# A change to a kernel

A Trainium2 kernel in raw Bass. Each change is traced through the code before it is run; then its result is given, and at the end why.

## The kernel

This version passes the check below.

~~~python
import concourse.bass as bass
from concourse import mybir
from contextlib import ExitStack
F32 = mybir.dt.float32
U32 = mybir.dt.uint32
ALU = mybir.AluOpType
ACT = mybir.ActivationFunctionType
AX_X = mybir.AxisListType.X
P = 128
BANK = 512
QUAD = 32
U_TILES = 3
W_SLOTS = 3
SLOTS = 8
T_LAG = 3
S_LAG = 3
V_LAG = 1
H_LAG = 3
GROUP_LAG = 3
TURN_FROM, TURN_BACK = 11, 6
LATE_UNITS = 14
SHARES = [(0, 1.0, 0.0, 0.0, 0.0), (14, 0.6, 0.28, 0.12, 0.0), (140, 0.52, 0.28, 0.0, 0.2)]
def cut_units(N, E, BB):
    owed = {by: 0.0 for by in "TSVH"}
    units, stretches = [], []
    def add(**d):
        at = [x for x in SHARES if x[0] <= len(units)][-1][1:]
        for by, share in zip("TSVH", at):
            owed[by] += share
        if d["by"] != "C":
            owed[d["by"]] -= 1
        else:
            owed["T"] -= 1
        units.append(dict(d, q=len(stretches) - 1))
    for s in range(2):
        for n in range(N // 2):
            stretches.append({"s": s, "n": n, "first": len(units), "w": 0 if n % 2 == 0 else 3 * E})
            if n % 2:
                add(s=s, n=n, by="C")
            many = n - n % 2
            for m in range(0, many, 4):
                if many - m < 4:
                    add(s=s, n=n, by="T", m=m)
                    continue
                at = [x for x in SHARES if x[0] <= len(units)][-1][1:]
                last = n == N // 2 - 1 and m + 8 > many - 4
                if last or owed["T"] + at[0] >= 1 or at[0] == 1:
                    add(s=s, n=n, by="T", m=m)
                    add(s=s, n=n, by="T", m=m + 2)
                else:
                    for c in range(2):
                        at = [x for x in SHARES if x[0] <= len(units)][-1][1:]
                        by = max([by for by, share in zip("SVH", at[1:]) if share > 0], key=lambda by: owed[by])
                        add(s=s, n=n, by=by, m=m, c=2 * s + c)
            stretches[-1]["end"] = len(units)
    for s in range(2):
        turned = [d for d in units if d["s"] == s and d["by"] in "TC"]
        groups = -(-(len(turned) + E // 8) // (QUAD // 2))
        for x, d in enumerate(turned):
            at = groups * (QUAD // 2) - len(turned) + x
            d["g"], d["r"] = divmod(at, QUAD // 2)
        flat = {}
        for d in units:
            if d["s"] == s and d["by"] not in "TC":
                d["z"] = flat.setdefault((d["n"], d["m"]), 16 * len(flat))
    return units, stretches
def group_counts(units, s):
    turned = 1 + max(d["g"] for d in units if d["s"] == s and d["by"] in "TC")
    flat = max([16 + d["z"] for d in units if d["s"] == s and d["by"] not in "TC"] + [0])
    return turned, flat
def cluster_pairs(n):
    a = 2 * n - 2
    return [((a, a + 1), (a + 1, a + 2)), ((a + 2, a), (a + 3, a)), ((a + 2, a + 3), (a + 3, a + 1))]
def tower_rows(N, E, BB, DC):
    units = cut_units(N, E, BB)[0]
    rows = []
    for s in range(2):
        turned, flat = group_counts(units, s)
        at = [None] * (P * (turned + -(-flat // P)))
        for d in units:
            if d["s"] != s:
                continue
            if d["by"] in "TC":
                tiles = cluster_pairs(d["n"]) if d["by"] == "C" else [
                    tuple((2 * (d["m"] + x) + y, 2 * d["n"] + h) for y in range(2)) for h in range(2) for x in range(2)]
                for t, halves in enumerate(tiles):
                    for y, pair in enumerate(halves):
                        at[d["g"] * P + t * QUAD + 2 * d["r"] + y] = tuple(sorted(pair))
            else:
                for h in range(2):
                    for x in range(8):
                        at[turned * P + d["z"] + 8 * h + x] = (2 * d["m"] + x, 2 * d["n"] + h)
        for x in range(DC):
            assert at[x] is None
            at[x] = x
        rows.append(at)
    return rows
def pairwise_tower_kernel(nc, dense_ctx, ids, tables, param, W_top1, b_top1, W_top2, b_top2, W_top3, out):
    B, N = ids.shape
    E = tables[0].shape[1]
    BB = B // P
    HALVES = 2
    PER = BB // HALVES
    PB = PER * P
    NC = N // 2
    DC = dense_ctx.shape[0] // 2
    H1, H2 = W_top2.shape
    M1, M2 = H1 // P, H2 // P
    ROOMS = 2
    assert 2 * E == P and BB == 4 and 2 * PB == BANK and N % 4 == 0 and DC == QUAD // 2 and M1 == 4 and M2 == 2
    units, stretches = cut_units(N, E, BB)
    NU, NQ = len(units), len(stretches)
    counts = [group_counts(units, s) for s in range(HALVES)]
    G = [t + -(-f // P) for t, f in counts]
    ZF = max(f for t, f in counts)
    def is_turned(u):
        return units[u]["by"] in "TC"
    def done_by(kinds, u):
        return sum(1 for x in units[:u + 1] if x["by"] in kinds)
    def rows_of(s, g):
        return P if g < counts[s][0] else min(P, counts[s][1] - (g - counts[s][0]) * P)
    def members(s, g):
        t = counts[s][0]
        return [u for u in range(NU) if units[u]["s"] == s and
                (units[u]["g"] == g if is_turned(u) else g >= t and units[u]["z"] // P == g - t)]
    def tiles_of(u):
        return range(3 if units[u]["by"] == "C" else 4)
    sum_at = {}
    after = 0
    turned_units = [u for u in range(NU) if is_turned(u)]
    for x, u in enumerate(turned_units):
        d = units[u]
        new = x > 0 and (d["s"], d["g"]) != (units[turned_units[x - 1]]["s"], units[turned_units[x - 1]]["g"])
        after = max(after, u + T_LAG + (GROUP_LAG if new else 0))
        if x + 1 < len(turned_units) and d["s"] == 0:
            after = min(after, NU - 1)
        sum_at.setdefault(after, []).append(u)
    summed_at = {u: at for at, us in sum_at.items() for u in us}
    def group_end(s, g):
        if g < counts[s][0]:
            return max(summed_at[u] for u in members(s, g))
        return max(u + {"S": S_LAG + 4, "V": V_LAG, "H": H_LAG}[units[u]["by"]] for u in members(s, g))
    early = [g for g in range(G[1]) if group_end(1, g) <= NU - LATE_UNITS]
    late = sorted([g for g in range(G[1]) if g not in early], key=lambda g: group_end(1, g))
    assert late[-1] == counts[1][0] - 1
    bank_at = {}
    taken = set()
    def place(u, what, step=1):
        while u in taken:
            u += 1
        taken.add(u)
        bank_at.setdefault(min(u, NU), []).append(what)
        return u + step
    for q in range(1, NQ):
        n = stretches[q]["n"]
        at = stretches[q]["first"]
        if q >= TURN_FROM:
            at = max(at - TURN_BACK, 0)
        if n == 0 and stretches[q]["s"] == 1:
            at = stretches[q + 1]["first"] - TURN_BACK - 2
        if q < TURN_FROM:
            bank_at.setdefault(at, []).append(("x", stretches[q]["s"], n))
            taken.add(at)
        else:
            place(at, ("x", stretches[q]["s"], n))
    after = 0
    for g in sorted(range(counts[0][0], G[0]), key=lambda g: group_end(0, g)):
        after = place(max(after, group_end(0, g) + 1), ("group", 0, g))
    after = max(after, max(group_end(0, g) for g in range(G[0])) + 2)
    for m in range(M1):
        after = place(after, ("layer1", 0, m), 3)
    reload_after = after
    for m in range(M2):
        after = place(after, ("layer2", 0, m), 3)
    after = place(after, ("layer3", 0, 0))
    assert reload_after < min(group_end(1, g) for g in range(G[1]) if g >= ROOMS)
    def room(s, g):
        return g if s == 0 else (G[0] + g) % (max(G) + ROOMS)
    after = 0
    for g in sorted([g for g in early if g >= counts[1][0]], key=lambda g: group_end(1, g)):
        after = place(max(after, group_end(1, g) + 1), ("group", 1, g))
    after = max([after] + [group_end(1, g) + 2 for g in early])
    for m in range(M1):
        after = place(after, ("part", 1, m), 2)
    assert after < NU
    bank_order = [("x", 0, 0)] + [e for u in range(NU + 1) for e in bank_at.get(u, [])]
    bank_count = {e: x + 1 for x, e in enumerate(bank_order)}
    emptied_at = {}
    for s in range(HALVES):
        for g in range(counts[s][0]):
            emptied_at.setdefault(group_end(s, g), []).append((s, g))
    zbank_order = [e for u in range(2 * NU) for e in emptied_at.get(u, [])]
    zbank_count = {e: x + 1 for x, e in enumerate(zbank_order)}
    reduce_at = {}
    for u in range(NU):
        if units[u]["by"] in "VH":
            reduce_at.setdefault(min(u + (V_LAG if units[u]["by"] == "V" else H_LAG), NU - 1), []).append(u)
    with ExitStack() as ctx:
        def sb(name, shape, dt=F32):
            return ctx.enter_context(nc.sbuf_tensor(name, shape, dt))
        def ps(name, shape):
            return ctx.enter_context(nc.psum_tensor(name, shape, F32))
        def sem(name):
            return ctx.enter_context(nc.semaphore(name))
        WIDE = max(x["w"] + (x["n"] - x["n"] % 2) * P for x in stretches)
        rows_id = sb("rows_id", [P, BB, N], ids.dtype)
        emb = sb("emb", [P, BB, N, E])
        xT = sb("xT", [P, HALVES, NC, PB])
        w = sb("w", [P, W_SLOTS, WIDE])
        prod = sb("prod", [P, SLOTS, 2 * BANK])
        z = sb("z", [P, BB, ZF])
        zT = sb("zT", [P, max(G) + ROOMS, PB])
        w1 = sb("w1", [P, max(G), H1])
        w2 = sb("w2", [P, M1, H2])
        w3 = sb("w3", [P, M2])
        b1 = sb("b1", [P, M1])
        b2 = sb("b2", [P, M2])
        dense = sb("dense", [QUAD, B])
        h1 = sb("h1", [P, M1, PB])
        h2 = sb("h2", [P, M2, PB])
        yT = sb("yT", [1, B])
        ident = sb("ident", [P, P])
        sel = sb("sel", [P, 2 * QUAD - 2])
        upsum = [ps(f"upsum{t}", [P, 2, BANK]) for t in range(U_TILES)]
        abank = ps("abank", [P, BANK])
        zbank = ps("zbank", [P, BANK])
        ids_in = sem("ids_in")
        weights_in = sem("weights_in")
        w1_in = sem("w1_in")
        gathered = [[sem(f"gathered{s}_{n}") for n in range(NC)] for s in range(HALVES)]
        w_in = [sem(f"w_in{t}") for t in range(W_SLOTS)]
        ident_zero = sem("ident_zero")
        ident_ready = sem("ident_ready")
        sel_zero = sem("sel_zero")
        sel_ready = sem("sel_ready")
        u_ready = sem("u_ready")
        multiplied = sem("multiplied")
        halved = sem("halved")
        reduced_v = sem("reduced_v")
        reduced_s = sem("reduced_s")
        summed = sem("summed")
        zbank_free = sem("zbank_free")
        abank_full = sem("abank_full")
        abank_free = sem("abank_free")
        l1_done = sem("l1_done")
        h1_ready = sem("h1_ready")
        l2_done = sem("l2_done")
        h2_ready = sem("h2_ready")
        y_done = sem("y_done")
        y_ready = sem("y_ready")
        stored = sem("stored")
        WEIGHTS = 16 * 5
        def slot(u):
            return prod[:, u % SLOTS, :]
        def z_view(u):
            d = units[u]
            return z[:, d["c"], d["z"]:d["z"] + 16]
        block = ctx.enter_context(nc.Block())
        @block.sync
        def _(sp):
            sp.dma_start(rows_id[:], ids.rearrange("(c p) f -> p c f", p=P)).then_inc(ids_in, 16)
            loads = [q for q in range(NQ) if stretches[q]["end"] > stretches[q]["first"]]
            at_param = {}
            at = 0
            for n in range(NC):
                at_param[n] = at
                at += (0 if n % 2 == 0 else 3 * E) + (n - n % 2) * P
            def load(x):
                d = stretches[loads[x]]
                cols = d["w"] + (d["n"] - d["n"] % 2) * P
                if x >= W_SLOTS:
                    sp.wait_ge(u_ready, stretches[loads[x - W_SLOTS]]["end"])
                sp.dma_start(w[:, x % W_SLOTS, 0:cols], param[:, at_param[d["n"]]:at_param[d["n"]] + cols]).then_inc(w_in[x % W_SLOTS], 16)
            for x in range(W_SLOTS):
                load(x)
            sp.dma_start(dense[:], dense_ctx).then_inc(weights_in, 16)
            sp.dma_start(b1[:], b_top1).then_inc(weights_in, 16)
            sp.dma_start(b2[:], b_top2).then_inc(weights_in, 16)
            sp.dma_start(w3[:], W_top3).then_inc(weights_in, 16)
            sp.dma_start(w2[:], W_top2.rearrange("(m p) n -> p m n", p=P)).then_inc(weights_in, 16)
            sp.dma_start(w1[:, 0:G[0], :], W_top1[0][:, 0:G[0], :]).then_inc(w1_in, 16)
            reloaded = False
            for x in range(W_SLOTS, len(loads)):
                if not reloaded and stretches[loads[x - W_SLOTS]]["end"] > reload_after:
                    sp.wait_ge(abank_full, bank_count[("layer1", 0, M1 - 1)])
                    sp.dma_start(w1[:, 0:G[1], :], W_top1[1][:, 0:G[1], :]).then_inc(w1_in, 16)
                    reloaded = True
                load(x)
            assert reloaded
            sp.wait_ge(y_ready, 1)
            sp.dma_start(out.rearrange("b o -> o b"), yT[:]).then_inc(stored, 16)
            sp.wait_ge(stored, 16)
        @block.gpsimd
        def _(pool):
            pool.memset(ident[:], 0.0).then_inc(ident_zero, 1)
            pool.wait_ge(ident_zero, 1)
            pool.affine_select(out=ident[:], in_=ident[:], compare_op=ALU.not_equal, fill=1.0, base=0,
                               pattern=[[-1, P]], channel_multiplier=1).then_inc(ident_ready, 1)
            pool.wait_ge(ids_in, 16)
            for s in range(HALVES):
                for n in range(NC):
                    for f in (2 * n, 2 * n + 1):
                        for c in range(s * PER, (s + 1) * PER):
                            pool.indirect_dma_start(
                                emb[:, c, f, :], None, tables[f],
                                bass.IndirectOffsetOnAxis(ap=rows_id[:, c, f:f + 1].bitcast(U32), axis=0),
                            ).then_inc(gathered[s][n], 16)
            for u in range(NU):
                if units[u]["by"] == "H":
                    pool.wait_ge(multiplied, u + 1)
                    p = slot(u).rearrange("p (q h f) -> p q h f", h=2, f=E // 2)
                    pool.tensor_tensor(p[:, :, 0, :], p[:, :, 0, :], p[:, :, 1, :], ALU.add).then_inc(halved, 1)
        @block.tensor
        def _(pe):
            pe.wait_ge(ident_ready, 1)
            events = [0]
            opened = {}
            def take_abank():
                if events[0]:
                    pe.wait_ge(abank_free, events[0])
                events[0] += 1
            def turn_x(s, n):
                pe.wait_ge(gathered[s][n], 16 * 2 * PER)
                take_abank()
                for c in range(PER):
                    last = pe.transpose(abank[:, c * P:(c + 1) * P],
                                        emb[:, s * PER + c, 2 * n:2 * n + 2, :].rearrange("p i e -> p (i e)"), ident[:])
                last.then_inc(abank_full, 1)
            def turn_group(s, g):
                us = members(s, g)
                for kinds, done in (("VH", reduced_v), ("S", reduced_s)):
                    mine = [u for u in us if units[u]["by"] in kinds]
                    if mine:
                        pe.wait_ge(done, done_by(kinds, mine[-1]))
                take_abank()
                at = (g - counts[s][0]) * P
                for c in range(PER):
                    last = pe.transpose(abank[0:rows_of(s, g), c * P:(c + 1) * P],
                                        z[:, s * PER + c, at:at + rows_of(s, g)], ident[:])
                last.then_inc(abank_full, 1)
            def layer1(to, s, m, groups, start, stop):
                for g in groups:
                    last = pe.matmul(to, w1[0:rows_of(s, g), g, m * P:(m + 1) * P], zT[0:rows_of(s, g), room(s, g), :],
                                     start=start and g == groups[0], stop=stop and g == groups[-1])
                return last
            def fill_abank(what, s, m):
                if what == "x":
                    turn_x(s, m)
                    return
                if what == "group":
                    turn_group(s, m)
                    return
                take_abank()
                to = abank[:, 0:PB]
                if what in ("layer1", "part") and m == 0:
                    pe.wait_ge(weights_in, WEIGHTS)
                    pe.wait_ge(w1_in, 16 * (s + 1))
                    groups = early if what == "part" else list(range(G[s]))
                    pe.wait_ge(zbank_free, max(zbank_count[(s, g)] for g in groups if g < counts[s][0]))
                if what == "layer1":
                    last = layer1(to, s, m, list(range(G[s])), True, True)
                if what == "part":
                    last = layer1(to, s, m, early, True, True)
                if what == "layer2":
                    for x in range(M1):
                        last = pe.matmul(to, w2[:, x, m * P:(m + 1) * P], h1[:, x, :], start=(x == 0), stop=(x == M1 - 1))
                if what == "layer3":
                    for x in range(M2):
                        last = pe.matmul(abank[0:1, 0:PB], w3[:, x:x + 1], h2[:, x, :], start=(x == 0), stop=(x == M2 - 1))
                last.then_inc(abank_full, 1)
            def sum_unit(u):
                d = units[u]
                s, g = d["s"], d["g"]
                pe.wait_ge(multiplied, u + 1)
                mine = [x for x in members(s, g)]
                first = {t: [x for x in mine if t in tiles_of(x)][0] for t in range(4)}
                final = {t: [x for x in mine if t in tiles_of(x)][-1] for t in range(4)}
                if u == mine[0]:
                    if zbank_count[(s, g)] > 1:
                        pe.wait_ge(zbank_free, zbank_count[(s, g)] - 1)
                    else:
                        pe.wait_ge(sel_ready, 1)
                    if g == 0:
                        pe.wait_ge(weights_in, WEIGHTS)
                        pe.matmul(zbank[0:QUAD, 0:PB], ident[0:QUAD, 0:QUAD], dense[:, s * PB:(s + 1) * PB], start=True, stop=False)
                for t in tiles_of(u):
                    last = pe.matmul(zbank[t * QUAD:(t + 1) * QUAD, 0:PB], sel[:, QUAD - 2 - 2 * d["r"]:2 * QUAD - 2 - 2 * d["r"]],
                                     slot(u)[:, t * PB:(t + 1) * PB], start=(u == first[t] and not (g == 0 and t == 0)),
                                     stop=(u == final[t]))
                last.then_inc(summed, 1)
            def cluster(u):
                d = units[u]
                s, n = d["s"], d["n"]
                t = upsum[u % U_TILES]
                lo, hi = slice(0, E), slice(E, 2 * E)
                ws = w[:, x_load % W_SLOTS, :]
                pe.matmul(t[:, 0, PB:2 * PB], ws[lo, E:3 * E], xT[lo, s, n - 1, :], start=True, stop=True)
                pe.matmul(t[0:E, 1, 0:PB], ws[hi, E:2 * E], xT[hi, s, n, :], start=True, stop=True)
                pe.matmul(t[E:2 * E, 0, 0:PB], ws[lo, 0:E], xT[lo, s, n, :], start=True, stop=True)
                pe.matmul(t[E:2 * E, 1, 0:PB], ws[hi, 2 * E:3 * E], xT[hi, s, n - 1, :], start=True, stop=True)
                return pe.matmul(t[0:E, 0, 0:PB], ws[hi, 0:E], xT[hi, s, n - 1, :], start=True, stop=True)
            x_load = -1
            turn_x(0, 0)
            for u in range(NU):
                d = units[u]
                for what, s, m in bank_at.get(u, []):
                    fill_abank(what, s, m)
                s, n = d["s"], d["n"]
                if u == stretches[d["q"]]["first"]:
                    x_load += 1
                    pe.wait_ge(abank_free, bank_count[("x", s, n)])
                    pe.wait_ge(w_in[x_load % W_SLOTS], 16 * (x_load // W_SLOTS + 1))
                if u >= U_TILES:
                    pe.wait_ge(multiplied, u - U_TILES + 1)
                if d["by"] == "C":
                    last = cluster(u)
                else:
                    base = stretches[d["q"]]["w"] + d["m"] * P
                    many = 2 if d["by"] == "T" else 1
                    for x in range(many):
                        for h in range(2):
                            rows = slice(h * E, (h + 1) * E)
                            if d["by"] == "T":
                                last = pe.matmul(upsum[u % U_TILES][:, h, x * PB:(x + 1) * PB],
                                                 w[rows, x_load % W_SLOTS, base + x * P:base + (x + 1) * P], xT[rows, s, n, :],
                                                 start=True, stop=True)
                            else:
                                at = (d["c"] - s * PER) * P
                                last = pe.matmul(upsum[u % U_TILES][:, h, :], xT[rows, s, n, at:at + P],
                                                 w[rows, x_load % W_SLOTS, base:base + BANK], start=True, stop=True)
                last.then_inc(u_ready, 1)
                for x in sum_at.get(u, []):
                    sum_unit(x)
            s = HALVES - 1
            homes = [(abank[:, 0:PB], None)] + [(upsum[x % U_TILES][:, h, 0:PB], x) for x, h in ((NU - 3, 0), (NU - 3, 1), (NU - 2, 0))]
            pe.wait_ge(abank_free, events[0])
            def lay_out(m):
                to, x = homes[m]
                if x is not None:
                    pe.wait_ge(multiplied, x + 1)
                pe.matmul(to, ident[:], h1[:, m, :], start=True, stop=False)
            flat_late = [g for g in late if g >= counts[s][0]]
            for g in flat_late:
                turn_group(s, g)
            if flat_late:
                pe.wait_ge(abank_free, events[0])
            rest = [x for at in sorted(sum_at) if at >= NU for x in sum_at[at]]
            for x in rest[:-1]:
                sum_unit(x)
            for m in range(M1):
                lay_out(m)
            sum_unit(rest[-1])
            pe.wait_ge(zbank_free, len(zbank_order))
            for m in range(M1):
                layer1(homes[m][0], s, m, late, False, True).then_inc(l1_done, 1)
            last_tile = upsum[(NU - 1) % U_TILES]
            for m in range(M1):
                pe.wait_ge(h1_ready, m + 1)
                for x in range(M2):
                    last = pe.matmul(last_tile[:, x, 0:PB], w2[:, m, x * P:(x + 1) * P], h1[:, m, :],
                                     start=(m == 0), stop=(m == M1 - 1))
                    if m == M1 - 1:
                        last.then_inc(l2_done, 1)
            for x in range(M2):
                pe.wait_ge(h2_ready, x + 1)
                last = pe.matmul(zbank[0:1, 0:PB], w3[:, x:x + 1], h2[:, x, :], start=(x == 0), stop=(x == M2 - 1))
            last.then_inc(y_done, 1)
        @block.vector
        def _(dve):
            dve.memset(sel[:], 0.0).then_inc(sel_zero, 1)
            dve.wait_ge(sel_zero, 1)
            dve.memset(sel[0:E, QUAD - 2:QUAD - 1], 1.0)
            dve.memset(sel[E:2 * E, QUAD - 1:QUAD], 1.0).then_inc(sel_ready, 1)
            def reduce(u):
                if units[u]["by"] == "H":
                    dve.wait_ge(halved, done_by("H", u))
                    v = slot(u).rearrange("p (q h f) -> p q h f", h=2, f=E // 2)[:, :, 0, :]
                else:
                    dve.wait_ge(multiplied, u + 1)
                    v = slot(u).rearrange("p (q f) -> p q f", f=E)
                dve.tensor_reduce(z_view(u), v, AX_X, ALU.add).then_inc(reduced_v, 1)
            for u in range(NU):
                d = units[u]
                s, n = d["s"], d["n"]
                if u >= SLOTS:
                    x = u - SLOTS
                    by = units[x]["by"]
                    if by in "TC":
                        dve.wait_ge(summed, done_by("TC", x))
                    elif by == "S":
                        dve.wait_ge(reduced_s, done_by("S", x))
                    else:
                        dve.wait_ge(reduced_v, done_by("VH", x))
                dve.wait_ge(u_ready, u + 1)
                t = upsum[u % U_TILES]
                to = slot(u)
                if d["by"] == "C":
                    dve.tensor_tensor(to[:, 0:2 * PB], t[:, 0, :], xT[:, s, n - 1:n + 1, :].rearrange("p m b -> p (m b)"), ALU.mult)
                    dve.tensor_tensor(to[:, 2 * PB:3 * PB], t[:, 1, 0:PB], xT[:, s, n, :], ALU.mult).then_inc(multiplied, 1)
                else:
                    if d["by"] == "T":
                        f = xT[:, s:s + 1, d["m"]:d["m"] + 2, :].rearrange("p s m b -> p s (m b)")
                    else:
                        f = emb[:, d["c"]:d["c"] + 1, 2 * d["m"]:2 * d["m"] + 8, :].rearrange("p c j f -> p c (j f)")
                    dve.tensor_tensor(to.rearrange("p (h q) -> p h q", h=2), t[:], f.broadcast_to([P, 2, BANK]),
                                      ALU.mult).then_inc(multiplied, 1)
                for x in reduce_at.get(u, []):
                    reduce(x)
        @block.scalar
        def _(act):
            events = [0]
            emptied = [0]
            def empty_abank(what, s, m):
                events[0] += 1
                act.wait_ge(abank_full, events[0])
                if what == "x":
                    act.activation(xT[:, s, m, :], abank[:, 0:PB], ACT.Copy).then_inc(abank_free, 1)
                if what == "group":
                    act.activation(zT[0:rows_of(s, m), room(s, m), :], abank[0:rows_of(s, m), 0:PB], ACT.Copy).then_inc(abank_free, 1)
                if what == "part":
                    act.activation(h1[:, m, :], abank[:, 0:PB], ACT.Identity, bias=b1[:, m:m + 1]).then_inc(abank_free, 1)
                if what == "layer1":
                    act.activation(h1[:, m, :], abank[:, 0:PB], ACT.Relu, bias=b1[:, m:m + 1]).then_inc(abank_free, 1)
                if what == "layer2":
                    act.activation(h2[:, m, :], abank[:, 0:PB], ACT.Relu, bias=b2[:, m:m + 1]).then_inc(abank_free, 1)
                if what == "layer3":
                    act.activation(yT[:, s * PB:(s + 1) * PB], abank[0:1, 0:PB], ACT.Copy).then_inc(abank_free, 1)
            def empty_zbank(s, g):
                emptied[0] += 1
                act.wait_ge(summed, done_by("TC", members(s, g)[-1]))
                act.activation(zT[:, room(s, g), :], zbank[:, 0:PB], ACT.Copy).then_inc(zbank_free, 1)
            def reduce(u):
                ring = slot(u)
                act.wait_ge(multiplied, u + 1)
                for x in range(16):
                    last = act.activation(ring[:, x * E:(x + 1) * E], ring[:, x * E:(x + 1) * E], ACT.Copy,
                                          accum_out=z_view(u)[:, x:x + 1])
                last.then_inc(reduced_s, 1)
            empty_abank("x", 0, 0)
            for u in range(NU + S_LAG):
                for what, s, m in bank_at.get(u, []):
                    empty_abank(what, s, m)
                for s, g in emptied_at.get(u, []):
                    if u < NU:
                        empty_zbank(s, g)
                if u >= S_LAG and units[u - S_LAG]["by"] == "S":
                    reduce(u - S_LAG)
            s = HALVES - 1
            for g in [g for g in late if g >= counts[s][0]]:
                empty_abank("group", s, g)
            empty_zbank(s, counts[s][0] - 1)
            homes = [abank[:, 0:PB]] + [upsum[x % U_TILES][:, h, 0:PB] for x, h in ((NU - 3, 0), (NU - 3, 1), (NU - 2, 0))]
            for m in range(M1):
                act.wait_ge(l1_done, m + 1)
                act.activation(h1[:, m, :], homes[m], ACT.Relu).then_inc(h1_ready, 1)
            for x in range(M2):
                act.wait_ge(l2_done, x + 1)
                act.activation(h2[:, x, :], upsum[(NU - 1) % U_TILES][:, x, 0:PB], ACT.Relu, bias=b2[:, x:x + 1]).then_inc(h2_ready, 1)
            act.wait_ge(y_done, 1)
            act.activation(yT[:, s * PB:(s + 1) * PB], zbank[0:1, 0:PB], ACT.Copy).then_inc(y_ready, 1)
def kernel(**inputs):
    import numpy as np
    import concourse.bacc as bacc
    from concourse.bass_utils import run_bass_kernel_spmd
    nc = bacc.Bacc("TRN2", target_bir_lowering=False, num_devices=1)
    arrays = {}
    def give(name, a):
        a = np.ascontiguousarray(a)
        arrays[name] = a
        return nc.dram_tensor(name, a.shape, mybir.dt.from_np(a.dtype), kind="ExternalInput").ap()
    named = {n: give(n, inputs[n]) for n in ("ids", "W_top2")}
    for n in ("b_top1", "b_top2", "W_top3"):
        named[n] = give(n, np.asarray(inputs[n]).reshape(-1, P).T)
    B, N = inputs["ids"].shape
    E = inputs["tbl_0"].shape[1]
    NP = N * (N - 1) // 2
    tables = [give(f"tbl_{f}", inputs[f"tbl_{f}"]) for f in range(N)]
    dense = np.asarray(inputs["dense_ctx"])
    DC = dense.shape[1]
    named["dense_ctx"] = give("dense_ctx", np.concatenate([dense.T, np.zeros_like(dense.T)], axis=0))
    def pair(i, j):
        return i * (N - 1) - i * (i - 1) // 2 + j - i - 1
    w1 = np.asarray(inputs["W_top1"])
    by_half = tower_rows(N, E, B // P, DC)
    groups = max(len(at) for at in by_half) // P
    parts = np.zeros((2, groups * P, w1.shape[1]), w1.dtype)
    for s, at in enumerate(by_half):
        for row, x in enumerate(at):
            if x is not None:
                parts[s, row] = w1[NP + x] if isinstance(x, int) else w1[pair(*x)]
    named["W_top1"] = give("W_top1", parts.reshape(2, groups, P, -1).transpose(0, 2, 1, 3))
    by_f = np.asarray(inputs["L0_rec_param"])
    parts = []
    for n in range(N // 2):
        if n % 2:
            tile = np.zeros((2 * E, 3 * E), by_f.dtype)
            (a0, a1), (b0, b1), (c0, c1) = cluster_pairs(n)
            for (mult, other), rows, cols in ((a0, E, 0), (a1, 0, 0), (b0, 0, E), (b1, 0, 2 * E), (c0, E, E), (c1, E, 2 * E)):
                m = by_f[:, pair(min(mult, other), max(mult, other)), :]
                tile[rows:rows + E, cols:cols + E] = m if other > mult else m.T
            parts.append(tile)
        many = 2 * (n - n % 2)
        part = np.zeros((2, E, many, E), by_f.dtype)
        for h in range(2):
            for j in range(many):
                part[h, :, j, :] = by_f[:, pair(j, 2 * n + h), :]
        parts.append(part.reshape(2 * E, -1))
    param = give("param", np.concatenate(parts, axis=1))
    out = nc.dram_tensor("out", (B, 1), F32, kind="ExternalOutput").ap()
    pairwise_tower_kernel(nc, tables=tables, param=param, out=out, **named)
    r = run_bass_kernel_spmd(nc, [arrays], core_ids=[0])
    return r.results[0]["out"]
~~~

## The check

Each version is built for the chip and then run in the instruction-level simulator with its race detector on. The run must end, and the outputs must be finite and agree with the reference within bounds. A version can fail by a data race, a semaphore race, a deadlock, NaN or inf, wrong values, a read of memory that it has not written, or a refusal by the build. The simulator fills memory that was never written with NaN and refuses most reads of bytes that still belong to an earlier tile.

## Change 1, to the kernel above

~~~diff
--- before.py
+++ after.py
@@ -9,6 +9,7 @@
 P = 128
 BANK = 512
 QUAD = 32
+DENSE = 16
 U_TILES = 3
 W_SLOTS = 3
 SLOTS = 8
@@ -17,12 +18,16 @@
 V_LAG = 1
 H_LAG = 3
 GROUP_LAG = 3
-TURN_FROM, TURN_BACK = 11, 6
+PAIR_LAG = 2
+TURN_FROM, TURN_BACK = 8, 6
+COPIED_BY_SCALAR, EMPTY_BACK = 4, 2
+NO_SCALAR = 12
 LATE_UNITS = 14
-SHARES = [(0, 1.0, 0.0, 0.0, 0.0), (14, 0.6, 0.28, 0.12, 0.0), (140, 0.52, 0.28, 0.0, 0.2)]
+SHARES = [(0, 0.58, 0.32, 0.1, 0.0), (112, 0.4, 0.3, 0.08, 0.22), (130, 0.4, 0.3, 0.0, 0.3)]
 def cut_units(N, E, BB):
     owed = {by: 0.0 for by in "TSVH"}
     units, stretches = [], []
+    total = 2 * sum((n - n % 2 + 2) // 4 * 2 - (n - n % 2) // 2 % 2 + n % 2 for n in range(N // 2))
     def add(**d):
         at = [x for x in SHARES if x[0] <= len(units)][-1][1:]
         for by, share in zip("TSVH", at):
@@ -44,25 +49,27 @@
                     continue
                 at = [x for x in SHARES if x[0] <= len(units)][-1][1:]
                 last = n == N // 2 - 1 and m + 8 > many - 4
-                if last or owed["T"] + at[0] >= 1 or at[0] == 1:
+                if last or owed["T"] + at[0] >= 1:
                     add(s=s, n=n, by="T", m=m)
                     add(s=s, n=n, by="T", m=m + 2)
                 else:
                     for c in range(2):
                         at = [x for x in SHARES if x[0] <= len(units)][-1][1:]
-                        by = max([by for by, share in zip("SVH", at[1:]) if share > 0], key=lambda by: owed[by])
+                        may = [by for by, share in zip("SVH", at[1:]) if share > 0 and (by != "S" or len(units) < total - NO_SCALAR)]
+                        by = max(may, key=lambda by: owed[by])
                         add(s=s, n=n, by=by, m=m, c=2 * s + c)
             stretches[-1]["end"] = len(units)
+    assert len(units) == total
     for s in range(2):
         turned = [d for d in units if d["s"] == s and d["by"] in "TC"]
-        groups = -(-(len(turned) + E // 8) // (QUAD // 2))
+        groups = -(-len(turned) // (QUAD // 2))
         for x, d in enumerate(turned):
             at = groups * (QUAD // 2) - len(turned) + x
             d["g"], d["r"] = divmod(at, QUAD // 2)
         flat = {}
         for d in units:
             if d["s"] == s and d["by"] not in "TC":
-                d["z"] = flat.setdefault((d["n"], d["m"]), 16 * len(flat))
+                d["z"] = flat.setdefault((d["n"], d["m"]), DENSE + 16 * len(flat))
     return units, stretches
 def group_counts(units, s):
     turned = 1 + max(d["g"] for d in units if d["s"] == s and d["by"] in "TC")
@@ -70,8 +77,8 @@
     return turned, flat
 def cluster_pairs(n):
     a = 2 * n - 2
-    return [((a, a + 1), (a + 1, a + 2)), ((a + 2, a), (a + 3, a)), ((a + 2, a + 3), (a + 3, a + 1))]
-def tower_rows(N, E, BB, DC):
+    return [((a, a + 1), (a + 1, a + 2)), ((a + 2, a + 3), (a + 3, a)), ((a + 2, a), (a + 3, a + 1))]
+def tower_rows(N, E, BB):
     units = cut_units(N, E, BB)[0]
     rows = []
     for s in range(2):
@@ -90,9 +97,8 @@
                 for h in range(2):
                     for x in range(8):
                         at[turned * P + d["z"] + 8 * h + x] = (2 * d["m"] + x, 2 * d["n"] + h)
-        for x in range(DC):
-            assert at[x] is None
-            at[x] = x
+        for x in range(DENSE):
+            at[turned * P + x] = x
         rows.append(at)
     return rows
 def pairwise_tower_kernel(nc, dense_ctx, ids, tables, param, W_top1, b_top1, W_top2, b_top2, W_top3, out):
@@ -103,11 +109,10 @@
     PER = BB // HALVES
     PB = PER * P
     NC = N // 2
-    DC = dense_ctx.shape[0] // 2
     H1, H2 = W_top2.shape
     M1, M2 = H1 // P, H2 // P
     ROOMS = 2
-    assert 2 * E == P and BB == 4 and 2 * PB == BANK and N % 4 == 0 and DC == QUAD // 2 and M1 == 4 and M2 == 2
+    assert 2 * E == P and BB == 4 and 2 * PB == BANK and N % 4 == 0 and dense_ctx.shape[1] == DENSE and M1 == 4 and M2 == 2
     units, stretches = cut_units(N, E, BB)
     NU, NQ = len(units), len(stretches)
     counts = [group_counts(units, s) for s in range(HALVES)]
@@ -126,20 +131,28 @@
     def tiles_of(u):
         return range(3 if units[u]["by"] == "C" else 4)
     sum_at = {}
-    after = 0
-    turned_units = [u for u in range(NU) if is_turned(u)]
-    for x, u in enumerate(turned_units):
-        d = units[u]
-        new = x > 0 and (d["s"], d["g"]) != (units[turned_units[x - 1]]["s"], units[turned_units[x - 1]]["g"])
-        after = max(after, u + T_LAG + (GROUP_LAG if new else 0))
-        if x + 1 < len(turned_units) and d["s"] == 0:
-            after = min(after, NU - 1)
-        sum_at.setdefault(after, []).append(u)
+    waiting = [u for u in range(NU) if is_turned(u)]
+    opened, closed_at = None, -GROUP_LAG
+    for at in range(NU + 2 * SLOTS):
+        now = []
+        for u in waiting[:2]:
+            group = (units[u]["s"], units[u]["g"])
+            if at < u + T_LAG or group != opened and (now or at < closed_at + GROUP_LAG):
+                break
+            now.append(u)
+            opened = group
+            if u == [x for x in range(NU) if is_turned(x) and (units[x]["s"], units[x]["g"]) == group][-1]:
+                closed_at = at
+        if len(now) == 2 or now and (at >= now[0] + T_LAG + PAIR_LAG or closed_at == at):
+            sum_at[at] = now
+            waiting = waiting[len(now):]
+        elif closed_at == at:
+            closed_at = -GROUP_LAG
     summed_at = {u: at for at, us in sum_at.items() for u in us}
     def group_end(s, g):
         if g < counts[s][0]:
             return max(summed_at[u] for u in members(s, g))
-        return max(u + {"S": S_LAG + 4, "V": V_LAG, "H": H_LAG}[units[u]["by"]] for u in members(s, g))
+        return max(u + {"S": S_LAG + 5, "V": V_LAG + 3, "H": H_LAG + 3}[units[u]["by"]] for u in members(s, g))
     early = [g for g in range(G[1]) if group_end(1, g) <= NU - LATE_UNITS]
     late = sorted([g for g in range(G[1]) if g not in early], key=lambda g: group_end(1, g))
     assert late[-1] == counts[1][0] - 1
@@ -183,8 +196,23 @@
     for m in range(M1):
         after = place(after, ("part", 1, m), 2)
     assert after < NU
+    for g in sorted([g for g in late if g >= counts[1][0]], key=lambda g: group_end(1, g)):
+        if max(after, group_end(1, g)) < NU - 1:
+            after = place(max(after, group_end(1, g)), ("group", 1, g))
+            assert after < NU
     bank_order = [("x", 0, 0)] + [e for u in range(NU + 1) for e in bank_at.get(u, [])]
     bank_count = {e: x + 1 for x, e in enumerate(bank_order)}
+    in_the_end = [g for g in late if g >= counts[1][0] and ("group", 1, g) not in bank_count]
+    def by_scalar(e):
+        return e[0] == "x" and e[1] == 0 and e[2] < COPIED_BY_SCALAR
+    vector_at = {}
+    after = 0
+    for u in range(NU + 1):
+        for e in bank_at.get(u, []):
+            if not by_scalar(e):
+                at_once = e[0] == "x" and e[1] == 0 and e[2] < TURN_FROM
+                after = max(after, u if at_once else u - EMPTY_BACK)
+                vector_at.setdefault(min(after, NU), []).append(e)
     emptied_at = {}
     for s in range(HALVES):
         for g in range(counts[s][0]):
@@ -215,7 +243,6 @@
         w3 = sb("w3", [P, M2])
         b1 = sb("b1", [P, M1])
         b2 = sb("b2", [P, M2])
-        dense = sb("dense", [QUAD, B])
         h1 = sb("h1", [P, M1, PB])
         h2 = sb("h2", [P, M2, PB])
         yT = sb("yT", [1, B])
@@ -226,6 +253,7 @@
         zbank = ps("zbank", [P, BANK])
         ids_in = sem("ids_in")
         weights_in = sem("weights_in")
+        dense_in = sem("dense_in")
         w1_in = sem("w1_in")
         gathered = [[sem(f"gathered{s}_{n}") for n in range(NC)] for s in range(HALVES)]
         w_in = [sem(f"w_in{t}") for t in range(W_SLOTS)]
@@ -249,7 +277,7 @@
         y_done = sem("y_done")
         y_ready = sem("y_ready")
         stored = sem("stored")
-        WEIGHTS = 16 * 5
+        WEIGHTS = 16 * 4
         def slot(u):
             return prod[:, u % SLOTS, :]
         def z_view(u):
@@ -273,14 +301,15 @@
                 sp.dma_start(w[:, x % W_SLOTS, 0:cols], param[:, at_param[d["n"]]:at_param[d["n"]] + cols]).then_inc(w_in[x % W_SLOTS], 16)
             for x in range(W_SLOTS):
                 load(x)
-            sp.dma_start(dense[:], dense_ctx).then_inc(weights_in, 16)
-            sp.dma_start(b1[:], b_top1).then_inc(weights_in, 16)
-            sp.dma_start(b2[:], b_top2).then_inc(weights_in, 16)
-            sp.dma_start(w3[:], W_top3).then_inc(weights_in, 16)
-            sp.dma_start(w2[:], W_top2.rearrange("(m p) n -> p m n", p=P)).then_inc(weights_in, 16)
-            sp.dma_start(w1[:, 0:G[0], :], W_top1[0][:, 0:G[0], :]).then_inc(w1_in, 16)
+            sp.dma_start(z[:, :, 0:DENSE], dense_ctx.rearrange("(c p) d -> p c d", p=P)).then_inc(dense_in, 16)
             reloaded = False
             for x in range(W_SLOTS, len(loads)):
+                if x == W_SLOTS + 6:
+                    sp.dma_start(b1[:], b_top1).then_inc(weights_in, 16)
+                    sp.dma_start(b2[:], b_top2).then_inc(weights_in, 16)
+                    sp.dma_start(w3[:], W_top3).then_inc(weights_in, 16)
+                    sp.dma_start(w2[:], W_top2.rearrange("(m p) n -> p m n", p=P)).then_inc(weights_in, 16)
+                    sp.dma_start(w1[:, 0:G[0], :], W_top1[0][:, 0:G[0], :]).then_inc(w1_in, 16)
                 if not reloaded and stretches[loads[x - W_SLOTS]]["end"] > reload_after:
                     sp.wait_ge(abank_full, bank_count[("layer1", 0, M1 - 1)])
                     sp.dma_start(w1[:, 0:G[1], :], W_top1[1][:, 0:G[1], :]).then_inc(w1_in, 16)
@@ -328,6 +357,8 @@
                 last.then_inc(abank_full, 1)
             def turn_group(s, g):
                 us = members(s, g)
+                if g == counts[s][0]:
+                    pe.wait_ge(dense_in, 16)
                 for kinds, done in (("VH", reduced_v), ("S", reduced_s)):
                     mine = [u for u in us if units[u]["by"] in kinds]
                     if mine:
@@ -380,12 +411,9 @@
                         pe.wait_ge(zbank_free, zbank_count[(s, g)] - 1)
                     else:
                         pe.wait_ge(sel_ready, 1)
-                    if g == 0:
-                        pe.wait_ge(weights_in, WEIGHTS)
-                        pe.matmul(zbank[0:QUAD, 0:PB], ident[0:QUAD, 0:QUAD], dense[:, s * PB:(s + 1) * PB], start=True, stop=False)
                 for t in tiles_of(u):
                     last = pe.matmul(zbank[t * QUAD:(t + 1) * QUAD, 0:PB], sel[:, QUAD - 2 - 2 * d["r"]:2 * QUAD - 2 - 2 * d["r"]],
-                                     slot(u)[:, t * PB:(t + 1) * PB], start=(u == first[t] and not (g == 0 and t == 0)),
+                                     slot(u)[:, t * PB:(t + 1) * PB], start=(u == first[t]),
                                      stop=(u == final[t]))
                 last.then_inc(summed, 1)
             def cluster(u):
@@ -394,11 +422,12 @@
                 t = upsum[u % U_TILES]
                 lo, hi = slice(0, E), slice(E, 2 * E)
                 ws = w[:, x_load % W_SLOTS, :]
-                pe.matmul(t[:, 0, PB:2 * PB], ws[lo, E:3 * E], xT[lo, s, n - 1, :], start=True, stop=True)
-                pe.matmul(t[0:E, 1, 0:PB], ws[hi, E:2 * E], xT[hi, s, n, :], start=True, stop=True)
+                pe.matmul(t[0:E, 0, 0:PB], ws[hi, 0:E], xT[hi, s, n - 1, :], start=True, stop=True)
                 pe.matmul(t[E:2 * E, 0, 0:PB], ws[lo, 0:E], xT[lo, s, n, :], start=True, stop=True)
-                pe.matmul(t[E:2 * E, 1, 0:PB], ws[hi, 2 * E:3 * E], xT[hi, s, n - 1, :], start=True, stop=True)
-                return pe.matmul(t[0:E, 0, 0:PB], ws[hi, 0:E], xT[hi, s, n - 1, :], start=True, stop=True)
+                pe.matmul(t[0:E, 1, 0:PB], ws[lo, E:2 * E], xT[lo, s, n - 1, :], start=True, stop=True)
+                pe.matmul(t[E:2 * E, 1, 0:PB], ws[hi, E:2 * E], xT[hi, s, n - 1, :], start=True, stop=True)
+                pe.matmul(t[0:E, 0, PB:2 * PB], ws[hi, 2 * E:3 * E], xT[hi, s, n, :], start=True, stop=True)
+                return pe.matmul(t[E:2 * E, 0, PB:2 * PB], ws[lo, 2 * E:3 * E], xT[lo, s, n - 1, :], start=True, stop=True)
             x_load = -1
             turn_x(0, 0)
             for u in range(NU):
@@ -433,22 +462,22 @@
                     sum_unit(x)
             s = HALVES - 1
             homes = [(abank[:, 0:PB], None)] + [(upsum[x % U_TILES][:, h, 0:PB], x) for x, h in ((NU - 3, 0), (NU - 3, 1), (NU - 2, 0))]
-            pe.wait_ge(abank_free, events[0])
             def lay_out(m):
                 to, x = homes[m]
                 if x is not None:
                     pe.wait_ge(multiplied, x + 1)
                 pe.matmul(to, ident[:], h1[:, m, :], start=True, stop=False)
-            flat_late = [g for g in late if g >= counts[s][0]]
-            for g in flat_late:
+            for g in in_the_end:
                 turn_group(s, g)
-            if flat_late:
-                pe.wait_ge(abank_free, events[0])
+            pe.wait_ge(abank_free, events[0])
             rest = [x for at in sorted(sum_at) if at >= NU for x in sum_at[at]]
-            for x in rest[:-1]:
+            for x in rest[:-2]:
                 sum_unit(x)
-            for m in range(M1):
+            for m in range(M1 - 1):
                 lay_out(m)
+            for x in rest[-2:-1]:
+                sum_unit(x)
+            lay_out(M1 - 1)
             sum_unit(rest[-1])
             pe.wait_ge(zbank_free, len(zbank_order))
             for m in range(M1):
@@ -479,7 +508,24 @@
                     dve.wait_ge(multiplied, u + 1)
                     v = slot(u).rearrange("p (q f) -> p q f", f=E)
                 dve.tensor_reduce(z_view(u), v, AX_X, ALU.add).then_inc(reduced_v, 1)
+            def empty_abank(what, s, m):
+                dve.wait_ge(abank_full, bank_count[(what, s, m)])
+                v = abank[:, 0:PB]
+                if what == "x":
+                    dve.tensor_copy(xT[:, s, m, :], v).then_inc(abank_free, 1)
+                if what == "group":
+                    dve.tensor_copy(zT[0:rows_of(s, m), room(s, m), :], abank[0:rows_of(s, m), 0:PB]).then_inc(abank_free, 1)
+                if what == "part":
+                    dve.tensor_scalar(h1[:, m, :], v, b1[:, m:m + 1], None, ALU.add).then_inc(abank_free, 1)
+                if what == "layer1":
+                    dve.tensor_scalar(h1[:, m, :], v, b1[:, m:m + 1], 0.0, ALU.add, ALU.max).then_inc(abank_free, 1)
+                if what == "layer2":
+                    dve.tensor_scalar(h2[:, m, :], v, b2[:, m:m + 1], 0.0, ALU.add, ALU.max).then_inc(abank_free, 1)
+                if what == "layer3":
+                    dve.tensor_copy(yT[:, s * PB:(s + 1) * PB], abank[0:1, 0:PB]).then_inc(abank_free, 1)
             for u in range(NU):
+                for what, s, m in vector_at.get(u, []):
+                    empty_abank(what, s, m)
                 d = units[u]
                 s, n = d["s"], d["n"]
                 if u >= SLOTS:
@@ -506,25 +552,17 @@
                                       ALU.mult).then_inc(multiplied, 1)
                 for x in reduce_at.get(u, []):
                     reduce(x)
+            for what, s, m in vector_at.get(NU, []):
+                empty_abank(what, s, m)
+            for g in in_the_end:
+                dve.wait_ge(abank_full, len(bank_order) + 1 + in_the_end.index(g))
+                dve.tensor_copy(zT[0:rows_of(1, g), room(1, g), :], abank[0:rows_of(1, g), 0:PB]).then_inc(abank_free, 1)
         @block.scalar
         def _(act):
-            events = [0]
             emptied = [0]
-            def empty_abank(what, s, m):
-                events[0] += 1
-                act.wait_ge(abank_full, events[0])
-                if what == "x":
-                    act.activation(xT[:, s, m, :], abank[:, 0:PB], ACT.Copy).then_inc(abank_free, 1)
-                if what == "group":
-                    act.activation(zT[0:rows_of(s, m), room(s, m), :], abank[0:rows_of(s, m), 0:PB], ACT.Copy).then_inc(abank_free, 1)
-                if what == "part":
-                    act.activation(h1[:, m, :], abank[:, 0:PB], ACT.Identity, bias=b1[:, m:m + 1]).then_inc(abank_free, 1)
-                if what == "layer1":
-                    act.activation(h1[:, m, :], abank[:, 0:PB], ACT.Relu, bias=b1[:, m:m + 1]).then_inc(abank_free, 1)
-                if what == "layer2":
-                    act.activation(h2[:, m, :], abank[:, 0:PB], ACT.Relu, bias=b2[:, m:m + 1]).then_inc(abank_free, 1)
-                if what == "layer3":
-                    act.activation(yT[:, s * PB:(s + 1) * PB], abank[0:1, 0:PB], ACT.Copy).then_inc(abank_free, 1)
+            def copy_turn(s, n):
+                act.wait_ge(abank_full, bank_count[("x", s, n)])
+                act.activation(xT[:, s, n, :], abank[:, 0:PB], ACT.Copy).then_inc(abank_free, 1)
             def empty_zbank(s, g):
                 emptied[0] += 1
                 act.wait_ge(summed, done_by("TC", members(s, g)[-1]))
@@ -536,18 +574,17 @@
                     last = act.activation(ring[:, x * E:(x + 1) * E], ring[:, x * E:(x + 1) * E], ACT.Copy,
                                           accum_out=z_view(u)[:, x:x + 1])
                 last.then_inc(reduced_s, 1)
-            empty_abank("x", 0, 0)
+            copy_turn(0, 0)
             for u in range(NU + S_LAG):
-                for what, s, m in bank_at.get(u, []):
-                    empty_abank(what, s, m)
+                for e in bank_at.get(u, []):
+                    if by_scalar(e):
+                        copy_turn(*e[1:])
                 for s, g in emptied_at.get(u, []):
                     if u < NU:
                         empty_zbank(s, g)
                 if u >= S_LAG and units[u - S_LAG]["by"] == "S":
                     reduce(u - S_LAG)
             s = HALVES - 1
-            for g in [g for g in late if g >= counts[s][0]]:
-                empty_abank("group", s, g)
             empty_zbank(s, counts[s][0] - 1)
             homes = [abank[:, 0:PB]] + [upsum[x % U_TILES][:, h, 0:PB] for x, h in ((NU - 3, 0), (NU - 3, 1), (NU - 2, 0))]
             for m in range(M1):
@@ -568,20 +605,17 @@
         a = np.ascontiguousarray(a)
         arrays[name] = a
         return nc.dram_tensor(name, a.shape, mybir.dt.from_np(a.dtype), kind="ExternalInput").ap()
-    named = {n: give(n, inputs[n]) for n in ("ids", "W_top2")}
+    named = {n: give(n, inputs[n]) for n in ("ids", "dense_ctx", "W_top2")}
     for n in ("b_top1", "b_top2", "W_top3"):
         named[n] = give(n, np.asarray(inputs[n]).reshape(-1, P).T)
     B, N = inputs["ids"].shape
     E = inputs["tbl_0"].shape[1]
     NP = N * (N - 1) // 2
     tables = [give(f"tbl_{f}", inputs[f"tbl_{f}"]) for f in range(N)]
-    dense = np.asarray(inputs["dense_ctx"])
-    DC = dense.shape[1]
-    named["dense_ctx"] = give("dense_ctx", np.concatenate([dense.T, np.zeros_like(dense.T)], axis=0))
     def pair(i, j):
         return i * (N - 1) - i * (i - 1) // 2 + j - i - 1
     w1 = np.asarray(inputs["W_top1"])
-    by_half = tower_rows(N, E, B // P, DC)
+    by_half = tower_rows(N, E, B // P)
     groups = max(len(at) for at in by_half) // P
     parts = np.zeros((2, groups * P, w1.shape[1]), w1.dtype)
     for s, at in enumerate(by_half):
@@ -595,7 +629,7 @@
         if n % 2:
             tile = np.zeros((2 * E, 3 * E), by_f.dtype)
             (a0, a1), (b0, b1), (c0, c1) = cluster_pairs(n)
-            for (mult, other), rows, cols in ((a0, E, 0), (a1, 0, 0), (b0, 0, E), (b1, 0, 2 * E), (c0, E, E), (c1, E, 2 * E)):
+            for (mult, other), rows, cols in ((a0, E, 0), (a1, 0, 0), (b0, E, 2 * E), (b1, 0, 2 * E), (c0, 0, E), (c1, E, E)):
                 m = by_f[:, pair(min(mult, other), max(mult, other)), :]
                 tile[rows:rows + E, cols:cols + E] = m if other > mult else m.T
             parts.append(tile)
~~~

### Trace

1. Hunks in order.
- Constants: `DENSE`, `PAIR_LAG`, `TURN_FROM` 8, `COPIED_BY_SCALAR`, `EMPTY_BACK`, new `SHARES`.
- `cut_units`: `total` assert, no late S units, flat `z` offsets start at 16.
- `cluster_pairs` swaps the first pairs of tiles 1 and 2; `tower_rows` puts the dense rows in the first flat group.
- `sum_at` rebuilt in pairs; larger `group_end` lags; late flat groups placed in the loop; `vector_at`, `in_the_end`.
- `dense` removed, `dense_in` added, `WEIGHTS` 64; dense DMA into `z[:, :, 0:16]`; weight DMAs moved to load 9.
- PE: `dense_in` wait, dense matmul removed, `cluster` becomes six matmuls into `upsum`, tail reordered.
- `abank` emptying moves to DVE, except x turns 0..3 of half 0.
- Host: raw `dense_ctx`, cluster tile layout.

2. Shapes. E=64, PB=256, so `upsum[:, 0, :]` is one 2 KiB bank and `[:, 1, :]` another. N is not printed. The `total` formula per stretch: n=1 gives 0-0+1=1; n=2 gives 2-1=1; n=3 gives 2; n=4 gives 2; n=5 gives 3; n=6 gives 4-1=3. The loop adds two units per full step of 4, one per remainder, one C for odd n; the counts agree and the assert holds.

3. Weights. Four DMAs increment `weights_in`, 4×16=64 equals `WEIGHTS`. `fill_abank` waits on it at m==0 of layer1, before DVE sees `abank_full` and reads `b1`. The removed block's `weights_in` wait guarded only `dense`. Dense: `pe.wait_ge(dense_in, 16)` precedes the transpose of flat group 0, which covers columns 0..127 of `z`; reductions write from column 16 up, disjoint.

4. Early schedule by hand. Stretch 0 is empty. Units: 0 C (n=1), 1 T (n=2), 2 C, 3 T (n=3). At stretch 4 owed T is 4×0.58-4=-1.68, so units 4 and 5 are flat. Unit 4: owed S 1.28, so S. Unit 5: S is 0.6, V is 0.5, so S. `bank_at`: x1 at 0, x2 at 1, x3 at 2, x4 at 4, x5 at 6. x1..x3 are copied by ACT; x4 by DVE at `vector_at[4]`. PE at u=4 turns x4 after `abank_free` reaches 4, waits `abank_free` 5; DVE at u=4 first waits `abank_full` 5, copies, then waits `u_ready` 5. No cycle. Increments of `abank_free` from two engines stay ordered, since each needs the next `abank_full`, which needs the previous `abank_free`.

5. `EMPTY_BACK`. DVE empties an event of PE step u at its own step u-2. Does PE reach step u without DVE passing u-2? PE step u-1 waits `multiplied` ≥ u-3 (unit u-4), and its sums of units ≤ u-4 wait ≥ u-3. DVE has multiplied units up to u-3, value u-2. Met. A flat group turned at u waits `reduced_v`: V member x is reduced at DVE step x+1, group placed at ≥ x+4, emptied at ≥ x+2. H member: reduced x+3, placed ≥ x+6, emptied ≥ x+4. Both come after the reduce. A new-group sum waits `zbank_free` from ACT, which needs only earlier sums and multiplies. Closed for these paths.

6. DVE reads its own copy. `xT[:, s, n]` written by DVE's `tensor_copy` is read by a DVE multiply that first waits `u_ready`; PE raised that after waiting `abank_free` ≥ `bank_count[("x", s, n)]`, attached to the copy. The chain orders it. `h1` for layer2: `take_abank` waits the count of the last layer1 emptying.

7. Slot reuse with pairs. A unit x is summed at most at about x+3+2, later at a group change; DVE step x+8 waits `summed`. PE step a needs `multiplied` ≥ a-2, unit a-3, so by that wait a up to x+10 would still proceed. A group change adds at most 3 after `closed_at`. The margin looks sufficient for typical units; the full table cannot be formed without N.

8. Cluster values. DVE multiplies bank 0 columns 0:256 by `xT[n-1]`, 256:512 by `xT[n]`, bank 1 by `xT[n]`. New tile 1 is (a+2, a+3) on the low rows and (a+3, a) on the high rows. Matmul 5 writes `t[0:E, 0, PB:]` from `xT[hi, n]` = feature a+3 with `ws[hi, 2E:3E]`, host `(b0, E, 2E)`. Matmul 6 uses `xT[lo, n-1]` = a, host `(b1, 0, 2E)`. Tile 2: matmul 3 uses a, `(c0, 0, E)`; matmul 4 uses a+1, `(c1, E, E)`. Each is `start=True, stop=True`; clearing bits leaves data. Values agree.

9. Cluster banks. Question: do two row tiles now write one bank and quadrant with nothing between them? The Trainium skill, in "PSUM — Partial Sum Buffer", states that different row tiles may not access the same bank at once, that software must synchronise them, and that two such writes of one tiling mode into one bank × quadrant collide. K=64 operands at partitions 0 and 64 are different row tiles.
Old order, as (row tile, bank, quadrants): lo b0 q0-3; hi b1 q0-1; lo b0 q2-3; hi b1 q2-3; hi b0 q0-1.
New order: 1 hi b0 q0-1; 2 lo b0 q2-3; 3 lo b1 q0-1; 4 hi b1 q2-3; 5 hi b0 q0-1; 6 lo b0 q2-3.
In the new order bank 0 q0-1 is written only by hi, bank 0 q2-3 only by lo, bank 1 q0-1 only by lo, bank 1 q2-3 only by hi. No bank × quadrant is shared across row tiles. But neighbours 1-2, 3-4 and 5-6 are different row tiles writing the same bank back to back, with no semaphore. In the old order every adjacent pair of differing row tiles used different banks; the one lo/hi sharing of bank 0 q0-1 was four instructions apart. The quoted AWS rule names the bank, the measurement names bank × quadrant. The same page records pairs of engines on different quadrants of one bank as clean. On the measured rule this closes; on the stricter wording it is a conflict at unit 0.

10. Paired sums. `sum_unit` writes `zbank` quadrant t from full-height `sel`; one row tile, program order. `start=(u == first[t])` clears per quadrant; C units skip t=3, and `first[3]` is the first T member. All 32 rows per quadrant are written, so `zbank` has no unwritten rows.

11. Tail. `empty_zbank` in the ACT loop runs only for u < NU; the final one covers just the last turned group. `rest` holds sums at ≥ NU; the last units are T by `last`, and right-aligned groups make the last group full with 16 members, so `rest` belongs to it. `rest[-1]` exists since unit NU-1 sums at ≥ NU+2. `in_the_end` waits `len(bank_order)+1+index`, matching `take_abank`. `lay_out(0)` follows `pe.wait_ge(abank_free, events[0])`. Layer 2 writes `last_tile` after `sum_unit(rest[-1])` waited `multiplied` NU. Late groups placed at ≥ `group_end`; a V or H member's reduce precedes the emptying by step 5. `zT` rooms of half 1 wrap onto half 0's only from g ≥ 2, under the `reload_after` assert, whose numbers depend on N.

12. Operands. DVE `tensor_scalar` has one PSUM input and an SBUF pointer scalar; legal. SBUF loses `dense`; `z` grows slightly; `w1` and `zT` follow max(G), not formable.

13. Weighing. No fault is certain. Waits traced in steps 4 to 7 and 11 close. The riskiest new access is the back-to-back hi/lo matmuls into one `upsum` bank; the output slices `t[0:E, ...]` and `t[E:2 * E, ...]` keep them in disjoint quadrants. A bank conflict there, met at unit 0, is the leading alternative, then a deadlock or assert in the N-dependent schedule. The forecast is a pass, with moderate confidence.

Verdict before the run: it passes the check (chance of passing: 57 in 100).

### Result

The version passed the check.

## Why change 1 passed

A near version failed with a data race:

~~~text
PsumBankConflict: PSUM bank conflict (core 0): PE WRITE(upsum0) and the earlier PE WRITE(upsum0) both use PSUM bank 0, partitions 0-31, and nothing orders them: the earlier instruction is PE instruction #5 and engine PE is only synchronized with PE instructions through #4. PSUM collision: two Tensor Engine matmuls from different row tiles (stationary operands at SBUF partitions 0 and 64, tiling mode 64x64) write the same PSUM bank quadrant (partitions 0-63 and 0-63) without ordering. The PE array runs different row tiles of one tiling mode concurrently; on trn2 this is NRT error 1004 (PSUM_COLLISION) at 4 or more fp32 columns per matmul and silently wrong sums at 1-2 columns.
[cut]
~~~

From that version to this one:

~~~diff
--- before.py
+++ after.py
@@ -78,5 +78,5 @@
 def cluster_pairs(n):
     a = 2 * n - 2
-    return [((a, a + 1), (a + 1, a + 2)), ((a + 2, a), (a + 3, a)), ((a + 2, a + 3), (a + 3, a + 1))]
+    return [((a, a + 1), (a + 1, a + 2)), ((a + 2, a + 3), (a + 3, a)), ((a + 2, a), (a + 3, a + 1))]
 def tower_rows(N, E, BB):
     units = cut_units(N, E, BB)[0]
@@ -423,10 +423,10 @@
                 lo, hi = slice(0, E), slice(E, 2 * E)
                 ws = w[:, x_load % W_SLOTS, :]
-                pe.matmul(t[0:E, 0, PB:2 * PB], ws[lo, E:2 * E], xT[lo, s, n - 1, :], start=True, stop=True)
-                pe.matmul(t[E:2 * E, 0, PB:2 * PB], ws[lo, 2 * E:3 * E], xT[lo, s, n - 1, :], start=True, stop=True)
-                pe.matmul(t[0:E, 1, 0:PB], ws[hi, E:2 * E], xT[hi, s, n, :], start=True, stop=True)
-                pe.matmul(t[E:2 * E, 1, 0:PB], ws[hi, 2 * E:3 * E], xT[hi, s, n - 1, :], start=True, stop=True)
+                pe.matmul(t[0:E, 0, 0:PB], ws[hi, 0:E], xT[hi, s, n - 1, :], start=True, stop=True)
                 pe.matmul(t[E:2 * E, 0, 0:PB], ws[lo, 0:E], xT[lo, s, n, :], start=True, stop=True)
-                return pe.matmul(t[0:E, 0, 0:PB], ws[hi, 0:E], xT[hi, s, n - 1, :], start=True, stop=True)
+                pe.matmul(t[0:E, 1, 0:PB], ws[lo, E:2 * E], xT[lo, s, n - 1, :], start=True, stop=True)
+                pe.matmul(t[E:2 * E, 1, 0:PB], ws[hi, E:2 * E], xT[hi, s, n - 1, :], start=True, stop=True)
+                pe.matmul(t[0:E, 0, PB:2 * PB], ws[hi, 2 * E:3 * E], xT[hi, s, n, :], start=True, stop=True)
+                return pe.matmul(t[E:2 * E, 0, PB:2 * PB], ws[lo, 2 * E:3 * E], xT[lo, s, n - 1, :], start=True, stop=True)
             x_load = -1
             turn_x(0, 0)
@@ -630,5 +630,5 @@
             tile = np.zeros((2 * E, 3 * E), by_f.dtype)
             (a0, a1), (b0, b1), (c0, c1) = cluster_pairs(n)
-            for (mult, other), rows, cols in ((a0, E, 0), (a1, 0, 0), (b0, 0, E), (b1, 0, 2 * E), (c0, E, E), (c1, E, 2 * E)):
+            for (mult, other), rows, cols in ((a0, E, 0), (a1, 0, 0), (b0, E, 2 * E), (b1, 0, 2 * E), (c0, 0, E), (c1, E, E)):
                 m = by_f[:, pair(min(mult, other), max(mult, other)), :]
                 tile[rows:rows + E, cols:cols + E] = m if other > mult else m.T
~~~

The riskiest place is `cluster`, where six matmuls whose stationary operands start at SBUF partition 0 (`lo`) or 64 (`hi`) write one `upsum` tile with no semaphore among them. The deciding rule stands in the message and in the Trainium skill's "PSUM — Partial Sum Buffer": TensorE writes from different row tiles of one tiling mode must not share a bank × quadrant unordered.

In the near version, the first matmul writes `t[0:E, 0, PB:2 * PB]` from `ws[lo, E:2 * E]` and the sixth writes `t[0:E, 0, 0:PB]` from `ws[hi, 0:E]`: bank 0, partitions 0-63, two row tiles, disjoint columns notwithstanding. It is the only such pair there, and it fits the message: unit 0 is a C unit writing `upsum0`, and the first matmul follows the four transposes of x turns 0 and 1, the fifth PE instruction.

The passing version gives each half one row tile: bank 0 low partitions `hi` only, bank 0 high `lo` only, bank 1 low `lo`, bank 1 high `hi`. The swap in `cluster_pairs` and the host tile layout keep the values matched.

The original kernel also wrote bank 0, partitions 0-63, from `lo` and `hi`. Its `lo` write, `t[:, 0, PB:2 * PB]`, covered 128 partitions from a stationary operand 128 columns wide, `ws[lo, E:3 * E]`, a different tiling mode from 64x64; the message limits concurrency to one mode, which likely protected it. The skill's AWS quote names the whole bank; the simulator accepted disjoint quadrants. The chip: not run.

The trace in hindsight. Step 9 decided it: its table of row tile, bank and quadrants shows none shared. The result settles its doubt for the simulator, where disjoint quadrants of one bank suffice, and settles the deadlock, assert and size doubts in steps 7, 11 and 12, which rested on the unprinted N.

Step 4 holds in "owed S 1.28, so S" but left a condition unstated: S units require `len(units) < total - NO_SCALAR`, so unit 4 is S only if `total` exceeds 16 and unit 5 only if it exceeds 17. The weight DMAs at `x == W_SLOTS + 6` need at least ten loads, so a passing run has N of 12 or more and `total` of 18 or more. The remaining figures (-1.68, 0.6, 0.5) recount correctly. Step 9 left the old order's shared quadrants explained only by distance, without the tiling mode.

To carry over. When a wide matmul is split into 64x64 matmuls or their outputs are rearranged in PSUM, list row tile, bank and quadrants for every write between semaphores, not just neighbours, and check that each bank × quadrant has a single row tile.
